# A change to a kernel

A Trainium2 kernel in Tile for eight cores. Each change is traced through the code before it is run; then its result is given, and at the end why.

## The inputs

From the reference program:

~~~python
kernel_name = 'mk_seq_postln_d1_jaxref_r8_7f11da'
def setup_float32(seed: int=0):
    np.random.seed(seed)
    _w = jnp.asarray
    def _L0_attn_setup():
        import jax, jax.numpy as jnp
        import numpy as np
        B, S, E, H = (2, 256, 256, 16)
        D = E // H
        NEG = -1e+30
        def alibi_slopes(n_heads):
            return jnp.asarray(2.0 ** (-8.0 * np.arange(1, n_heads + 1) / n_heads), dtype=jnp.float32)
        key = jax.random.key(0)
        ks = jax.random.split(key, 5)
        sc = 0.02
        return {'x': jax.random.normal(ks[0], (B, S, E), dtype=jnp.float32), 'Wq': jax.random.normal(ks[1], (E, E), dtype=jnp.float32) * sc, 'Wk': jax.random.normal(ks[2], (E, E), dtype=jnp.float32) * sc, 'Wv': jax.random.normal(ks[3], (E, E), dtype=jnp.float32) * sc, 'Wo': jax.random.normal(ks[4], (E, E), dtype=jnp.float32) * sc, 'bo': jnp.zeros((E,), dtype=jnp.float32)}
    _L0_attn_in = _L0_attn_setup()
    def _L0_ffn_setup():
        import jax, jax.numpy as jnp
        import numpy as np
        H = 256
        E = 64
        I = 64
        SI = 64
        TOP_K = 8
        B, T = (2, 64)
        key = jax.random.key(0)
        ks = jax.random.split(key, 8)
        s = 0.02
        return {'h': jax.random.normal(ks[0], (B, T, H), jnp.float32), 'gate_w': jax.random.normal(ks[1], (E, H), jnp.float32) * s, 'gu_w': jax.random.normal(ks[2], (E, 2 * I, H), jnp.float32) * s, 'dp_w': jax.random.normal(ks[3], (E, H, I), jnp.float32) * s, 'sh_gate_w': jax.random.normal(ks[4], (SI, H), jnp.float32) * s, 'sh_up_w': jax.random.normal(ks[5], (SI, H), jnp.float32) * s, 'sh_down_w': jax.random.normal(ks[6], (H, SI), jnp.float32) * s, 'sh_gate1_w': jax.random.normal(ks[7], (1, H), jnp.float32) * s}
    _L0_ffn_in = _L0_ffn_setup()
    _d = {'L0_attn_x': _L0_attn_in['x'], 'L0_attn_Wq': _L0_attn_in['Wq'], 'L0_attn_Wk': _L0_attn_in['Wk'], 'L0_attn_Wv': _L0_attn_in['Wv'], 'L0_attn_Wo': _L0_attn_in['Wo'], 'L0_attn_bo': _L0_attn_in['bo'], 'L0_ffn_gate_w': _L0_ffn_in['gate_w'], 'L0_ffn_gu_w': _L0_ffn_in['gu_w'], 'L0_ffn_dp_w': _L0_ffn_in['dp_w'], 'L0_ffn_sh_gate_w': _L0_ffn_in['sh_gate_w'], 'L0_ffn_sh_up_w': _L0_ffn_in['sh_up_w'], 'L0_ffn_sh_down_w': _L0_ffn_in['sh_down_w'], 'L0_ffn_sh_gate1_w': _L0_ffn_in['sh_gate1_w']}
    _x0 = _d['L0_attn_x']
    _d['L0_attn_x'] = jax.random.normal(jax.random.fold_in(jax.random.key(0), 1), (4, 512, 256), dtype=_x0.dtype)
    del _x0
    return _d
def setup_inputs():
    return {k: jnp.asarray(v).astype(jnp.bfloat16) for k, v in setup_float32(0).items()}
~~~

## The kernel

This version passes the check below.

~~~python
import numpy as np
import ml_dtypes
import concourse.bass as bass
from concourse import mybir
BF = mybir.dt.bfloat16
F32 = mybir.dt.float32
AF = mybir.ActivationFunctionType
OP = mybir.AluOpType
GROUPS = [list(range(8))]
def input_shard_spec():
    batch = ("core_a", "core_b")
    every = ("core_a", "core_b", "hbm")
    return {
        "L0_attn_x": (batch, None, None),
        "L0_ffn_gu_w": (every, None, None),
        "L0_ffn_dp_w": (every, None, None),
    }
def _split3(a):
    out = []
    rest = np.asarray(a, np.float32)
    for _ in range(3):
        p = rest.astype(ml_dtypes.bfloat16)
        out.append(p)
        rest = rest - p.astype(np.float32)
    return out
def _constants():
    bf = ml_dtypes.bfloat16
    slopes = (2.0 ** (-8.0 * np.arange(1, 17) / 16)).astype(np.float32)
    ident = np.eye(128).astype(bf)
    kaug = np.zeros((4, 32, 512), bf)
    j = np.arange(512)
    for s in range(3):
        kaug[:, 16 + s] = (j % 128).astype(bf)
        kaug[:, 19 + s] = (j - j % 128).astype(bf)
        kaug[:, 22 + s] = np.ones(512, bf)
    qaug = np.zeros((4, 32, 4, 256), bf)
    q2 = 2.0 * np.arange(256, dtype=np.float32)
    for g in range(4):
        for r in range(4):
            sl = slopes[4 * g + r]
            sp = _split3(np.full(256, sl, np.float32))
            cp = _split3(-sl * q2)
            for s in range(3):
                qaug[r, 16 + s, g] = sp[s]
                qaug[r, 19 + s, g] = sp[s]
                qaug[r, 22 + s, g] = cp[s]
    kq = np.concatenate([kaug.reshape(128, 512), qaug.reshape(128, 1024)], axis=1)
    jl, ql = np.arange(128)[:, None], np.arange(64)[None, :]
    mask = np.stack([(jl <= 2 * ql + p) for p in range(2)], axis=1).astype(bf)
    return ident, np.ascontiguousarray(kq), np.ascontiguousarray(mask)
def kernel(tc, ins, outs):
    nc = tc.nc
    out = outs[0]
    ident_d, kq_d, mask_d = (nc.inline_tensor(a, name=n) for a, n in zip(_constants(), ("c_id", "c_kq", "c_mask")))
    x = ins["L0_attn_x"]
    wd = [nc.dram_tensor(f"w_route{b}", [65, 128], BF) for b in range(2)]
    with tc.sbuf_pool(name="keep", bufs=1) as kp, tc.sbuf_pool(name="work", bufs=3) as wp:
        ident = kp.tile([128, 128], BF, name="ident")
        xf = kp.tile([128, 4, 256], BF, name="xf")
        xo = kp.tile([128, 2, 256], BF, name="xo")
        kq = kp.tile([128, 1536], BF, name="kq")
        mask = kp.tile([128, 64], BF, name="mask")
        wq = kp.tile([128, 2, 256], BF, name="wq")
        wk = kp.tile([128, 2, 256], BF, name="wk")
        wv = kp.tile([128, 2, 256], BF, name="wv")
        wo = kp.tile([128, 2, 256], BF, name="wo")
        bo = kp.tile([1, 256], BF, name="bo")
        gun = kp.tile([128, 4, 2, 256], BF, name="gun")
        dpn = kp.tile([128, 2, 8, 64], BF, name="dpn")
        gwn = kp.tile([65, 256], BF, name="gwn")
        shn = kp.tile([128, 256], BF, name="shn")
        sdn = kp.tile([128, 2, 64], BF, name="sdn")
        def wload(eng, t, n):
            eng.dma_start(out=t[:], in_=ins["L0_attn_" + n].rearrange("(k p) e -> p k e", p=128))
        gu = ins["L0_ffn_gu_w"].rearrange("(k two) (g i) h -> two i k g h", two=2, g=2)
        dpv = ins["L0_ffn_dp_w"].rearrange("e (t p) i -> p t e i", p=128)
        xv = x[0].rearrange("(b p two) e -> p b two e", two=2, p=128)
        nc.sync.dma_start(out=xf[:], in_=x[0].rearrange("(b p) e -> p b e", p=128))
        nc.scalar.dma_start(out=ident[:], in_=ident_d[:, :])
        wload(nc.scalar, wk, "Wk")
        wload(nc.sync, wq, "Wq")
        nc.sync.dma_start(out=kq[:, 0:768], in_=kq_d[:, 0:768])
        for e2 in range(2):
            for g in range(2):
                nc.sync.dma_start(out=gun[64 * e2:64 * e2 + 64, :, g, :], in_=gu[e2][:, :, g, :])
        for t in range(2):
            nc.sync.dma_start(out=dpn[:, t], in_=dpv[:, t])
        wload(nc.scalar, wv, "Wv")
        nc.gpsimd.dma_start(out=kq[:, 768:1536], in_=kq_d[:, 768:1536])
        par = nc.gpsimd.partition_id() % 2
        nc.gpsimd.dma_start(out=mask[:], in_=mask_d[:, bass.ds(par, 1), :].rearrange("p o e -> p (o e)"))
        nc.gpsimd.dma_start(out=xo[:], in_=xv[:, :, bass.ds(par, 1), :].rearrange("p b o e -> p b (o e)"))
        wload(nc.gpsimd, wo, "Wo")
        nc.gpsimd.dma_start(out=gwn[0:64, :], in_=ins["L0_ffn_gate_w"][:, :])
        nc.gpsimd.dma_start(out=gwn[64:65, :], in_=ins["L0_ffn_sh_gate1_w"][:, :])
        nc.gpsimd.dma_start(out=bo[:], in_=ins["L0_attn_bo"][:].unsqueeze(0))
        nc.gpsimd.dma_start(out=shn[0:64, :], in_=ins["L0_ffn_sh_gate_w"][:, :])
        nc.gpsimd.dma_start(out=shn[64:128, :], in_=ins["L0_ffn_sh_up_w"][:, :])
        nc.gpsimd.dma_start(out=sdn[:], in_=ins["L0_ffn_sh_down_w"].rearrange("(t p) i -> p t i", p=128))
        wqs = kp.tile([128, 2, 16, 32], BF, name="wqs")
        wks = kp.tile([128, 2, 16, 32], BF, name="wks")
        vaug = kp.tile([128, 4, 16, 17], BF, name="vaug")
        ones1 = kp.tile([1, 128], BF, name="ones1")
        mhalf = kp.tile([128, 1], F32, name="mhalf")
        pa = [kp.tile([128, 2, 512], BF, name=f"pa{i}") for i in range(4)]
        pb = [kp.tile([128, 4, 256], BF, name=f"pb{i}") for i in range(4)]
        zw = kp.tile([128, 512], BF, name="zw")
        nc.vector.memset(zw[:], 0.0)
        nc.vector.memset(wks[:, :, :, 16:32], 0.0)
        nc.vector.memset(wqs[:, :, :, 16:32], 0.0)
        nc.vector.memset(vaug[:, :, :, 16:17], 1.0)
        nc.vector.memset(ones1[:], 1.0)
        nc.vector.memset(mhalf[:], -0.5)
        for t in pa + pb:
            nc.vector.memset(t[:, :, 0:64], 0.0)
        xT = kp.tile([128, 2, 512], BF, name="xT")
        xoT = kp.tile([128, 2, 256], BF, name="xoT")
        ks = [kp.tile([128, 512], BF, name=f"ks{g}") for g in range(4)]
        qs = [kp.tile([128, 256], BF, name=f"qs{g}") for g in range(4)]
        mine = [kp.tile([128, 768], BF, name=f"mine{k}") for k in range(4)]
        every = [kp.tile([128, 8, 768], BF, name=f"every{k}") for k in range(4)]
        x1 = [kp.tile([128, 256], F32, name=f"x1_{b}") for b in range(2)]
        x1T = [kp.tile([128, 2, 128], BF, name=f"x1T{b}") for b in range(2)]
        gwT = kp.tile([128, 2, 65], BF, name="gwT")
        shT = kp.tile([128, 2, 128], BF, name="shT")
        sdT = kp.tile([64, 256], BF, name="sdT")
        wb = [kp.tile([128, 32, 128], BF, name=f"wb{b}") for b in range(2)]
        wsh = [kp.tile([64, 128], BF, name=f"wsh{b}") for b in range(2)]
        ybuf = [kp.tile([128, 256], BF, name=f"ybuf{b}") for b in range(2)]
        yall = [kp.tile([128, 8, 256], BF, name=f"yall{b}") for b in range(2)]
        def layernorm(src, dsts):
            st = wp.tile([128, 6], F32, name="st")
            mv = wp.tile([128, 2], F32, name="mv")
            ve = wp.tile([128, 1], F32, name="ve")
            rs = wp.tile([128, 1], F32, name="rs")
            nc.vector.bn_stats(st[:], src)
            nc.vector.bn_aggr(mv[:], st[:])
            nc.vector.tensor_scalar(ve[:], mv[:, 1:2], 1e-5, None, op0=OP.add)
            nc.gpsimd.tensor_tensor(rs[:], ve[:], mhalf[:], op=OP.pow)
            for d in dsts:
                nc.vector.tensor_scalar(d, src, mv[:, 0:1], rs[:], op0=OP.subtract, op1=OP.mult)
        with (
            tc.collective(replica_groups=GROUPS, shared_outs=[e[:] for e in every] + [t[:] for t in yall], sems=6) as cc,
            tc.psum_pool(name="ps", bufs=1) as pp,
        ):
            def misc(shape, dt=F32):
                return pp.tile(shape, dt, name="misc", bufs=2)
            def av_tile(b):
                return pp.tile([128, 272], F32, name=f"av{b}", bufs=1)
            av = [av_tile(b)[:].rearrange("p (h d) -> p h d", d=17) for b in range(2)]
            started = [False, False]
            def av_mm(b, h, lhsT, kb):
                nc.tensor.matmul(av[b][:, h, :], lhsT, vaug[:, kb, h, :], start=not started[b], stop=True, skip_group_check=True)
                started[b] = True
            def warm_up():
                t = misc([128, 512])
                for _ in range(6):
                    nc.tensor.matmul(t[:], zw[:, 0:128], zw[:], start=True, stop=True, skip_group_check=True)
            def x_transposes():
                for kt in range(2):
                    t = misc([128, 512], BF)
                    for b in range(4):
                        nc.tensor.transpose(t[:, 128 * b:128 * b + 128], xf[:, b, 128 * kt:128 * kt + 128], ident[:])
                    if kt == 0:
                        nc.vector.tensor_copy(xT[:, kt, :], t[:])
                    else:
                        nc.scalar.copy(xT[:, kt, :], t[:])
                    nc.vector.tensor_copy(xoT[:, kt, :], xT[:, kt, bass.ds(dpar, 256, 2)])
            def proj(g):
                t = misc([128, 512])
                for kt in range(2):
                    nc.tensor.matmul(t[:], wks[:, kt, 4 * g:4 * g + 4, :].rearrange("p h d -> p (h d)"), xT[:, kt, :], start=kt == 0, stop=kt == 1)
                nc.vector.tensor_tensor(ks[g][:], t[:], kq[:, 0:512], op=OP.add)
                t = misc([128, 256])
                for kt in range(2):
                    nc.tensor.matmul(t[:], wqs[:, kt, 4 * g:4 * g + 4, :].rearrange("p h d -> p (h d)"), xoT[:, kt, :], start=kt == 0, stop=kt == 1)
                nc.vector.tensor_tensor(qs[g][:], t[:], kq[:, 512 + 256 * g:768 + 256 * g], op=OP.add)
            def vproj(b):
                t = misc([128, 256])
                for kt in range(2):
                    nc.tensor.matmul(t[:], xT[:, kt, 128 * b:128 * b + 128], wv[:, kt, :], start=kt == 0, stop=kt == 1)
                nc.vector.tensor_copy(vaug[:, b, :, 0:16], t[:].rearrange("p (h d) -> p h d", d=16))
            def prep(k):
                t = misc([128, 768], BF)
                for g in range(2):
                    for kt in range(2):
                        c = (2 * g + kt) * 128
                        nc.tensor.transpose(t[:, c:c + 128], gun[:, k, g, 128 * kt:128 * kt + 128], ident[:])
                for kt in range(2):
                    nc.tensor.transpose(t[:, 512 + 128 * kt:640 + 128 * kt], dpn[:, kt, 2 * k:2 * k + 2, :].rearrange("p e i -> p (e i)"), ident[:])
                nc.vector.tensor_copy(mine[k][:], t[:])
            ctr = [0, 0]
            def score(s, col, g, r, kb, q0, q1):
                nc.tensor.matmul(s[:, r % 2, col:col + q1 - q0], ks[g][32 * r:32 * r + 32, 128 * kb:128 * kb + 128], qs[g][32 * r:32 * r + 32, q0:q1], start=True, stop=True)
            def exp_mask(p, s, cols):
                nc.scalar.activation(p[:, :, 64:], s, AF.Exp, scale=0.25)
                dg = p[:].rearrange("p i (c e) -> p i c e", e=64)[:, :, cols, :]
                nc.vector.tensor_tensor(dg, dg, mask[:].unsqueeze(1).unsqueeze(1).broadcast_to([128, p.shape[1], 2, 64]), op=OP.mult)
            def head_tile(g, half, blk1_only):
                s = sp.tile([128, 2, 512], F32, name="s", bufs=2)
                p = pa[ctr[0] % 4]
                ctr[0] += 1
                for i in range(2):
                    r = 2 * half + i
                    if blk1_only:
                        score(s, 64, g, r, 3, 192, 256)
                        score(s, 128, g, r, 2, 128, 256)
                        score(s, 256, g, r, 1, 128, 256)
                        score(s, 384, g, r, 0, 128, 256)
                    else:
                        score(s, 64, g, r, 1, 64, 256)
                        score(s, 256, g, r, 0, 0, 256)
                exp_mask(p, s[:, :, 64:512], slice(1, 3) if blk1_only else slice(1, 5, 3))
                def finish():
                    for i in range(2):
                        h = 4 * g + 2 * half + i
                        if blk1_only:
                            for n, kb in enumerate((3, 2, 1, 0)):
                                av_mm(1, h, p[:, i, 128 * n:128 * n + 128], kb)
                        else:
                            av_mm(0, h, p[:, i, 256:384], 0)
                            av_mm(0, h, p[:, i, 0:128], 1)
                            av_mm(1, h, p[:, i, 384:512], 0)
                            av_mm(1, h, p[:, i, 128:256], 1)
                return finish
            def quad_tile(gs, half, b):
                s = sp.tile([128, 2, 512], F32, name="s", bufs=2)
                p = pb[ctr[1] % 4]
                ctr[1] += 1
                for j in range(2):
                    for i in range(2):
                        r = 2 * half + i
                        score(s, 256 * j + 64, gs[j], r, 2 * b + 1, 128 * b + 64, 128 * b + 128)
                        score(s, 256 * j + 128, gs[j], r, 2 * b, 128 * b, 128 * b + 128)
                exp_mask(p, s[:].rearrange("p i (j c) -> p (i j) c", j=2)[:, :, 64:256], slice(1, 3))
                def finish():
                    for i in range(2):
                        for j in range(2):
                            h = 4 * gs[j] + 2 * half + i
                            av_mm(b, h, p[:, 2 * i + j, 128:256], 2 * b)
                            av_mm(b, h, p[:, 2 * i + j, 0:128], 2 * b + 1)
                return finish
            def small_weights():
                t = misc([128, 2, 66], BF)
                for kt in range(2):
                    nc.tensor.transpose(t[:, kt, 0:65], gwn[:, 128 * kt:128 * kt + 128], ident[0:65, 0:65])
                nc.vector.tensor_copy(gwT[:], t[:, :, 0:65])
                t = misc([128, 2, 128], BF)
                for kt in range(2):
                    nc.tensor.transpose(t[:, kt, :], shn[:, 128 * kt:128 * kt + 128], ident[:])
                nc.vector.tensor_copy(shT[:], t[:])
                t = misc([64, 256], BF)
                for kt in range(2):
                    nc.tensor.transpose(t[:, 128 * kt:128 * kt + 128], sdn[:, kt, :], ident[:])
                nc.vector.tensor_copy(sdT[:], t[:])
            def post_attention(b):
                rz = wp.tile([128, 16], F32, name="rz")
                nc.vector.reciprocal(rz[:], av[b][:, :, 16])
                ctx = wp.tile([128, 256], BF, name="ctx")
                nc.vector.tensor_tensor(ctx[:].rearrange("p (h d) -> p h d", d=16), av[b][:, :, 0:16], rz[:].unsqueeze(2).broadcast_to([128, 16, 16]), op=OP.mult)
                yield
                t = misc([128, 256], BF)
                for kt in range(2):
                    nc.tensor.transpose(t[:, 128 * kt:128 * kt + 128], ctx[:, 128 * kt:128 * kt + 128], ident[:])
                ctxT = wp.tile([128, 256], BF, name="ctxT")
                nc.vector.tensor_copy(ctxT[:], t[:])
                yield
                o = misc([128, 256])
                nc.tensor.matmul(o[:], ident[:], xo[:, b, :], start=True, stop=False)
                nc.tensor.matmul(o[:], ones1[:], bo[:], start=False, stop=False)
                for kt in range(2):
                    nc.tensor.matmul(o[:], ctxT[:, 128 * kt:128 * kt + 128], wo[:, kt, :], start=False, stop=kt == 1)
                x1b = wp.tile([128, 256], BF, name="x1b")
                layernorm(o[:], [x1b[:], x1[b][:]])
                yield
                t = misc([128, 256], BF)
                for kt in range(2):
                    nc.tensor.transpose(t[:, 128 * kt:128 * kt + 128], x1b[:, 128 * kt:128 * kt + 128], ident[:])
                nc.vector.tensor_copy(x1T[b][:].rearrange("p k q -> p (k q)"), t[:])
            def router(b):
                t = misc([128, 65])
                for kt in range(2):
                    nc.tensor.matmul(t[:], x1T[b][:, kt, :], gwT[:, kt, :], start=kt == 0, stop=kt == 1)
                lg = wp.tile([128, 65], F32, name="lg")
                nc.vector.tensor_copy(lg[:], t[:])
                m8 = wp.tile([128, 8], F32, name="m8")
                nc.vector.max(m8[:], lg[:, 0:64])
                nm = wp.tile([128, 1], F32, name="nm")
                nc.vector.tensor_scalar(nm[:], m8[:, 0:1], -0.5, None, op0=OP.mult)
                th = wp.tile([128, 65], F32, name="th")
                nc.scalar.activation(th[:, 0:64], lg[:, 0:64], AF.Tanh, bias=nm[:], scale=0.5)
                nc.scalar.activation(th[:, 64:65], lg[:, 64:65], AF.Tanh, scale=0.5)
                lr = wp.tile([128, 64], F32, name="lr")
                nc.vector.match_replace(lr[:], m8[:], lg[:, 0:64], -3.0e38)
                mk = wp.tile([128, 64], F32, name="mk")
                nc.vector.tensor_tensor(mk[:], lr[:], lg[:, 0:64], op=OP.not_equal)
                den = wp.tile([128, 64], F32, name="den")
                nc.vector.tensor_scalar(den[:], th[:, 0:64], -1.0, 1.0, op0=OP.mult, op1=OP.add)
                nc.vector.reciprocal(den[:], den[:])
                e = wp.tile([128, 64], F32, name="e")
                nc.vector.scalar_tensor_tensor(e[:], th[:, 0:64], 1.0, mk[:], op0=OP.add, op1=OP.mult)
                e2 = wp.tile([128, 64], F32, name="e2")
                sm = wp.tile([128, 1], F32, name="sm")
                nc.vector.scalar_tensor_tensor(e2[:], e[:], 1.0, den[:], op0=OP.mult, op1=OP.mult, accum_out=sm[:])
                rd = wp.tile([128, 1], F32, name="rd")
                nc.vector.reciprocal(rd[:], sm[:])
                w = wp.tile([128, 65], BF, name="w")
                nc.gpsimd.tensor_scalar(w[:, 64:65], th[:, 64:65], 0.5, 0.5, op0=OP.mult, op1=OP.add)
                nc.vector.tensor_scalar(w[:, 0:64].rearrange("p (two k r) -> p r k two", two=2, k=4), e2[:].rearrange("p (r k two) -> p r k two", two=2, k=4), rd[:], None, op0=OP.mult)
                yield
                t = misc([65, 128], BF)
                nc.tensor.transpose(t[:], w[:], ident[:])
                wT = wp.tile([65, 128], BF, name="wT")
                nc.vector.tensor_copy(wT[:], t[:])
                nc.sync.dma_start(out=wd[b][:, :], in_=wT[:])
                for c in range(2):
                    for e2 in range(2):
                        src = wd[b][32 * e2 + 16 * c:32 * e2 + 16 * c + 16, :].rearrange("n t -> (n t)")
                        nc.sync.dma_start(out=wb[b][64 * e2:64 * e2 + 64, 16 * c:16 * c + 16, :].rearrange("p n t -> p (n t)"), in_=src.unsqueeze(0).broadcast_to([64, 2048]))
                nc.sync.dma_start(out=wsh[b][:], in_=wd[b][64:65, :].broadcast_to([64, 128]))
            dpar = nc.vector.partition_id() % 2
            nc.vector.tensor_copy(wks[:, :, :, 0:16], wk[:].rearrange("p k (h d) -> p k h d", d=16))
            nc.vector.tensor_copy(wqs[:, :, :, 0:16], wq[:].rearrange("p k (h d) -> p k h d", d=16))
            def send(k):
                inc = cc.remote_dma_broadcast_einops(every[k][:], mine[k][:], remote_sem=cc.sems[k], repeat="R p f -> S p R f")
                cc.wait_inc(cc.sems[k], inc, acquire=[every[k][:]])
            acc = [None, None]
            pend = {}
            def gu(gp, b, u):
                k, r0 = u // 4, 2 * (u % 4)
                gt = gp.tile([128, 2, 2, 128], F32, name="gt", bufs=4)
                for j in range(2):
                    for g in range(2):
                        for kt in range(2):
                            c = (2 * g + kt) * 128
                            nc.tensor.matmul(gt[:, j, g, :], every[k][:, r0 + j, c:c + 128], x1T[b][:, kt, :], start=kt == 0, stop=kt == 1)
                sg = wp.tile([128, 2, 128], BF, name="sg", bufs=4)
                nc.scalar.activation(sg[:], gt[:, :, 0, :], AF.Silu)
                h1 = wp.tile([128, 2, 128], BF, name="h1", bufs=20)
                nc.vector.tensor_tensor(h1[:], sg[:], gt[:, :, 1, :], op=OP.mult)
                pend[b, u] = h1
            def down(b, u):
                k, r0 = u // 4, 2 * (u % 4)
                h1 = pend.pop((b, u))
                h2 = wp.tile([128, 2, 128], BF, name="h2", bufs=12)
                nc.vector.tensor_tensor(h2[:], h1[:], wb[b][:, 8 * k + r0:8 * k + r0 + 2, :], op=OP.mult)
                if acc[b] is None:
                    acc[b] = av_tile(b)
                    first = True
                else:
                    first = False
                for j in range(2):
                    nc.tensor.matmul(acc[b][:, 0:256], h2[:, j, :], every[k][:, r0 + j, 512:768], start=first and j == 0, stop=False, skip_group_check=True)
            def shared_gu(gp, b):
                gt = gp.tile([128, 2, 2, 128], F32, name="gt", bufs=4)
                for g in range(2):
                    for kt in range(2):
                        nc.tensor.matmul(gt[0:64, 0, g, :], shT[:, kt, 64 * g:64 * g + 64], x1T[b][:, kt, :], start=kt == 0, stop=kt == 1)
                sg = wp.tile([64, 128], BF, name="sgs")
                nc.scalar.activation(sg[:], gt[0:64, 0, 0, :], AF.Silu)
                h1 = wp.tile([64, 128], BF, name="h1s")
                nc.vector.tensor_tensor(h1[:], sg[:], gt[0:64, 0, 1, :], op=OP.mult)
                pend[b, "s"] = h1
            def shared_down(b):
                h2 = wp.tile([64, 128], BF, name="h2s")
                nc.vector.tensor_tensor(h2[:], pend.pop((b, "s"))[:], wsh[b][:], op=OP.mult)
                nc.tensor.matmul(acc[b][:, 0:256], h2[:], sdT[:], start=False, stop=False, skip_group_check=True)
            def finish_block(b):
                y = wp.tile([128, 256], F32, name="y")
                nc.vector.tensor_tensor(y[:], acc[b][:, 0:256], x1[b][:], op=OP.add)
                layernorm(y[:], [ybuf[b][:]])
                cc.remote_dma_broadcast_einops(yall[b][:], ybuf[b][:], remote_sem=cc.sems[4 + b], repeat="R p f -> S p R f")
            ov = out.rearrange("n (b p two) e -> b p n (two e)", b=2, two=2)
            def store_block(b):
                cc.wait_inc(cc.sems[4 + b], 16, acquire=[yall[b][:]])
                nc.sync.dma_start(out=ov[b], in_=yall[b][:].rearrange("p (n two) e -> p n (two e)", two=2))
            def nx(g):
                next(g, None)
            with tc.manual_schedule(engines={mybir.EngineType.PE, mybir.EngineType.Activation, mybir.EngineType.Pool}):
                with tc.psum_pool(name="ps_s", bufs=1) as sp:
                    warm_up()
                    x_transposes()
                    proj(0)
                    t00 = head_tile(0, 0, False)
                    t01 = head_tile(0, 1, False)
                    proj(1)
                    vproj(0)
                    vproj(1)
                    t10 = head_tile(1, 0, False)
                    t00()
                    t11 = head_tile(1, 1, False)
                    t01()
                    proj(2)
                    prep(0)
                    send(0)
                    proj(3)
                    t10()
                    q0 = quad_tile((2, 3), 0, 0)
                    prep(1)
                    send(1)
                    t11()
                    q1 = quad_tile((2, 3), 1, 0)
                    vproj(2)
                    vproj(3)
                    prep(2)
                    q0()
                    q2 = quad_tile((0, 1), 0, 1)
                    q1()
                    c0 = post_attention(0)
                    nx(c0)
                    prep(3)
                    q3 = quad_tile((0, 1), 1, 1)
                    nx(c0)
                    q2()
                    h0 = head_tile(2, 0, True)
                    nx(c0)
                    send(2)
                    q3()
                    h1_ = head_tile(2, 1, True)
                    small_weights()
                    h0()
                    h2_ = head_tile(3, 0, True)
                    h1_()
                    nx(c0)
                    h3_ = head_tile(3, 1, True)
                    h2_()
                    r0 = router(0)
                    nx(r0)
                    h3_()
                with tc.psum_pool(name="ps_g", bufs=1, reuse_waits="tile") as gp:
                    c1 = post_attention(1)
                    nx(c1)
                    gu(gp, 0, 0)
                    gu(gp, 0, 1)
                    nx(c1)
                    gu(gp, 0, 2)
                    gu(gp, 0, 3)
                    nx(c1)
                    gu(gp, 0, 4)
                    nx(r0)
                    send(3)
                    gu(gp, 0, 5)
                    gu(gp, 0, 6)
                    gu(gp, 0, 7)
                    nx(c1)
                    r1 = router(1)
                    nx(r1)
                    shared_gu(gp, 0)
                    for u in range(0, 4):
                        gu(gp, 1, u)
                    shared_gu(gp, 1)
                    nx(r1)
                    for u in range(8, 12):
                        gu(gp, 0, u)
                        down(0, 2 * u - 16)
                        down(0, 2 * u - 15)
                    for u in range(4, 8):
                        gu(gp, 1, u)
                        down(0, u + 4)
                    for u in range(8, 12):
                        gu(gp, 1, u)
                        down(1, u - 8)
                    shared_down(0)
                    for u in range(12, 16):
                        gu(gp, 0, u)
                        if u > 12:
                            down(0, u - 1)
                        down(1, u - 8)
                    gu(gp, 1, 12)
                    down(0, 15)
                    finish_block(0)
                    gu(gp, 1, 13)
                    shared_down(1)
                    for u in range(8, 11):
                        down(1, u)
                    gu(gp, 1, 14)
                    down(1, 11)
                    down(1, 12)
                    store_block(0)
                    gu(gp, 1, 15)
                    down(1, 13)
                    down(1, 14)
                    down(1, 15)
                    finish_block(1)
                    store_block(1)
~~~

## The check

Each version is built for the chip and then run in the instruction-level simulator with its race detector on. The run must end, and the outputs must be finite and agree with the reference within bounds. A version can fail by a data race, a semaphore race, a deadlock, NaN or inf, wrong values, a read of memory that it has not written, or a refusal by the build. The simulator fills memory that was never written with NaN and refuses most reads of bytes that still belong to an earlier tile. Tile gives a tile its slot at its first write; tiles of one tag take their slots in the order in which the code first writes them, while other ready work may be reordered; a deadlock over slots is found when the kernel is built. The race detector takes semaphore waits and drains, with what follows from them, as order. Queue order serves between TensorE's matmuls and transposes, except in the row-tile case below; on another engine it does not order a compute instruction's write after an earlier compute instruction's read, whatever the distance. It also counts as data races, when nothing orders them, two engines on one PSUM bank and 32-partition quadrant, reads included; two matmuls from different row tiles of one tiling mode into one bank and quadrant; and two Pool instructions in which different Q7 cores both read or both write the same 16 partitions, the cores being counted from each operand's start partition. A wait on an engine's compute instruction covers its earlier compute instructions. Most reads of SBUF or PSUM bytes last written under another tensor's name are refused, padding included.

## Change 1, to the kernel above

~~~diff
--- before.py
+++ after.py
@@ -195,7 +195,7 @@
             def exp_mask(p, s, cols):
                 nc.scalar.activation(p[:, :, 64:], s, AF.Exp, scale=0.25)
                 dg = p[:].rearrange("p i (c e) -> p i c e", e=64)[:, :, cols, :]
-                nc.vector.tensor_tensor(dg, dg, mask[:].unsqueeze(1).unsqueeze(1).broadcast_to([128, p.shape[1], 2, 64]), op=OP.mult)
+                nc.gpsimd.tensor_tensor(dg, dg, mask[:].unsqueeze(1).unsqueeze(1).broadcast_to([128, p.shape[1], 2, 64]), op=OP.mult)
             def head_tile(g, half, blk1_only):
                 s = sp.tile([128, 2, 512], F32, name="s", bufs=2)
                 p = pa[ctr[0] % 4]
@@ -244,11 +244,11 @@
                 t = misc([128, 2, 66], BF)
                 for kt in range(2):
                     nc.tensor.transpose(t[:, kt, 0:65], gwn[:, 128 * kt:128 * kt + 128], ident[0:65, 0:65])
-                nc.vector.tensor_copy(gwT[:], t[:, :, 0:65])
+                nc.gpsimd.tensor_copy(gwT[:], t[:, :, 0:65])
                 t = misc([128, 2, 128], BF)
                 for kt in range(2):
                     nc.tensor.transpose(t[:, kt, :], shn[:, 128 * kt:128 * kt + 128], ident[:])
-                nc.vector.tensor_copy(shT[:], t[:])
+                nc.gpsimd.tensor_copy(shT[:], t[:])
                 t = misc([64, 256], BF)
                 for kt in range(2):
                     nc.tensor.transpose(t[:, 128 * kt:128 * kt + 128], sdn[:, kt, :], ident[:])
~~~

### Trace

1. The diff, hunk by hunk.
 - Hunk 1, `exp_mask`: the in-place mask multiply of `dg` moves from `nc.vector` to `nc.gpsimd`. Buffers: `p` (one of `pa[0..3]` or `pb[0..3]`, SBUF, BF) and `mask` (SBUF, BF, [128, 64], broadcast).
 - Hunk 2, first line, `small_weights`: the copy `gwT[:]` from `t[:, :, 0:65]` moves to `nc.gpsimd`. `t` is `misc([128, 2, 66], BF)`.
 - Hunk 2, second line: the copy `shT[:]` from `t[:]` moves to `nc.gpsimd`. `t` is `misc([128, 2, 128], BF)`.
 - The third copy, into `sdT`, stays on `nc.vector`.

2. Hunk 1, operands. `p` comes from `kp.tile([128, 2, 512], BF, ...)` or `kp.tile([128, 4, 256], BF, ...)`, and `kp` is `tc.sbuf_pool`. `mask` is from `kp` too. For a head tile with `blk1_only` False, `p` viewed with e=64 is [128, 2, 8, 64]; `slice(1, 5, 3)` picks c = 1 and 4, giving [128, 2, 2, 64]. The broadcast has shape [128, 2, 2, 64]. With `blk1_only` True, `slice(1, 3)` picks 1 and 2, the same shape. For a quad tile the view is [128, 4, 4, 64], `slice(1, 3)` gives [128, 4, 2, 64], and `p.shape[1]` is 4. Shapes agree in all three forms, with every operand starting at partition 0 in SBUF, bf16. No PSUM operand: `s` is read only by `nc.scalar.activation`.

3. Hunk 1, order. Is the Pool multiply ordered after the exp and before the attention matmuls? The writer is ScalarE on `p[:, :, 64:]`, the reader is `av_mm` through `p[:, i, ...]`. Tile tracks these tile accesses and emits cross-engine waits. Reuse for the first trips: `pa[0]` at t00, `pa[1]` at t01, `pa[2]` at t10, `pa[3]` at t11, then `pa[0]` again at h0, after `t00()` has been written in the code. The exp of h0 must wait on those matmuls and on the multiply; both are tracked accesses. In-place `dg` has each Q7 core reading and writing its own 16 partitions, as the operands all start at partition 0.

4. Hunk 1, placement in the Pool stream. `mask` is loaded by `nc.gpsimd.dma_start(out=mask[:], ...)`, issued before the first `head_tile`. The manual schedule keeps Pool in code order. Could Pool wait on something behind it? At t00 the multiply needs exp of t00, which needs `proj(0)`, which needs `wk`, `wq`, `kq`, `xf`: all input loads issued earlier, with `kq[:, 768:1536]` also on the Pool queue earlier. The broadcast sends are later in the same stream and need `mine[k]`, written by VectorE from `prep`. At send(0), earlier Pool work is t00, t01, t10 and t11 masks, whose inputs come from PE and ScalarE instructions preceding send(0) in code. No cycle forms there.

5. Hunk 2, first line. `misc` is defined as `return pp.tile(shape, dt, name="misc", bufs=2)` and `pp` is `tc.psum_pool(name="ps", bufs=1)`. So `t` lies in PSUM, as it must: it receives `nc.tensor.transpose(t[:, kt, 0:65], ...)`, and TensorE has no other output memory. The new line has GpSimd reading `t[:, :, 0:65]`. Is that legal? The Trainium skill's PSUM page states that GpSimd has neither a read nor a write path to PSUM and that any GpSimd op with a PSUM operand fails the compiler back end's verifier. The engine is named explicitly as `nc.gpsimd`, not `nc.any`, so no routing by Tile can shift it.

6. Hunk 2, second line. `t = misc([128, 2, 128], BF)` is again PSUM, and `nc.gpsimd.tensor_copy(shT[:], t[:])` reads it. The same rule applies a second time. The destinations `gwT` and `shT` are SBUF, so only the source operand offends.

7. Reach. `small_weights()` is called unconditionally, after `h1_ = head_tile(2, 1, True)`, on every core. Both illegal instructions are therefore in every build; no runtime branch skips them.

8. Weighing. Hunk 1 moves an SBUF-only multiply, with shapes that agree and tracked dependencies; it adds latency on Pool but no fault found. Hunk 2 puts a PSUM source on GpSimd in two instructions, which holds on every schedule and precedes any simulation, since it is a property of the operands. A data race or wrong value could only be met by a kernel that got built. The forecast is a refusal by the build at the `gwT` copy, the first of the two in code order.

Verdict before the run: the build refuses it (chance of passing: 2 in 100).

### Result

The version was refused by the build.

~~~text
ValueError: I-510 (InstTensorCopy): ins[0], tensor 'misc_507', is in PSUM, which the Pool engine (nc.gpsimd) cannot read or write, and the compiler refuses it. Issue this instruction on nc.vector or nc.scalar, or give it a tensor in SBUF
~~~

## Trying a fix

Steps 5 and 6 found this fault. The message's tensor 'misc_507', ins[0] of the InstTensorCopy I-510, is likely the `misc([128, 2, 66], BF)` tile that feeds `gwT`; the `shT` copy repeats the slip. Both lines must read PSUM from VectorE or ScalarE, while the mask multiply stays on Pool.

~~~diff
--- before.py
+++ after.py
@@ -245,9 +245,9 @@
                 for kt in range(2):
                     nc.tensor.transpose(t[:, kt, 0:65], gwn[:, 128 * kt:128 * kt + 128], ident[0:65, 0:65])
-                nc.gpsimd.tensor_copy(gwT[:], t[:, :, 0:65])
+                nc.vector.tensor_copy(gwT[:], t[:, :, 0:65])
                 t = misc([128, 2, 128], BF)
                 for kt in range(2):
                     nc.tensor.transpose(t[:, kt, :], shn[:, 128 * kt:128 * kt + 128], ident[:])
-                nc.gpsimd.tensor_copy(shT[:], t[:])
+                nc.vector.tensor_copy(shT[:], t[:])
                 t = misc([64, 256], BF)
                 for kt in range(2):
~~~

With both copies on `nc.vector`, as in the passing kernel, no Pool instruction has a PSUM operand. What remains is the Pool mask multiply: SBUF bf16 operands, all from partition 0, ordered by tracked accesses. The risk is a hidden order fault in the Pool stream, where multiplies now stand between sends and the `pow` of `layernorm`; each depends only on work written earlier, so a deadlock is unlikely. Chance of passing: 88 in 100.

The patched version passed the check.

The run confirms that the build accepts the version once both copies are back on `nc.vector`; the patched version was not run on a chip. The patch cures the fault. It gives up the two copy moves, the part of the change that could not stand, and keeps the mask multiply on Pool. By the message, `nc.scalar.copy` on both lines is another mend, which keeps the copies off VectorE; it was not run. No run tested either line alone.

## Why change 1 failed

GpSimd has no path to PSUM, as the Trainium skill's PSUM page states, and TensorE can write its transposes nowhere else. A copy that takes a transpose out of PSUM therefore belongs to VectorE or ScalarE. In the first kernel both copies stood on `nc.vector`, which can read PSUM; nothing else protected them.

The trace in hindsight. The forecast was right. Step 5 decided it, and steps 6 and 7 hold as well.

The refusal by itself settles nothing about the order and deadlock questions of steps 3 and 4, since no program was built. The patched version still has the Pool multiply in `exp_mask`, and it passed, so the check found no fault in it there. Step 3 rests its order on Tile tracking tile accesses and does not trace the waits one by one.

To carry over. When an instruction is moved to GpSimd, trace each operand back to the pool that allocates it, and check that none is a PSUM tile, such as the output of a transpose.
